# A change to a kernel

A Trainium2 kernel in Tile. Each change is traced through the code before it is run; then its result is given, and at the end why.

## The inputs

From the reference program:

~~~python
kernel_name = 'mk_pixart_resid_d2_seqx_r8_7837e1'
~~~

The reference program's inputs, by name, type and shape:

~~~text
x: float32 [16, 128, 128]
cond_1024: float32 [16, 128]
ctx_1024: float32 [16, 77, 128]
L0_xcond_attn1_wq: float32 [128, 1024]
L0_xcond_attn1_wk: float32 [128, 1024]
L0_xcond_attn1_wv: float32 [128, 1024]
L0_xcond_attn1_wo: float32 [1024, 128]
L0_xcond_attn1_bo: float32 [128]
L0_xcond_attn2_wq: float32 [128, 1024]
L0_xcond_attn2_wk: float32 [128, 1024]
L0_xcond_attn2_wv: float32 [128, 1024]
L0_xcond_attn2_wo: float32 [1024, 128]
L0_xcond_attn2_bo: float32 [128]
L0_xcond_ff_w1: float32 [128, 1024]
L0_xcond_ff_b1: float32 [1024]
L0_xcond_ff_w2: float32 [512, 128]
L0_xcond_ff_b2: float32 [128]
L0_xcond_norm1_w: float32 [128, 256]
L0_xcond_norm1_b: float32 [256]
L0_xcond_norm2_w: float32 [128, 256]
L0_xcond_norm2_b: float32 [256]
L0_xcond_norm3_w: float32 [128, 256]
L0_xcond_norm3_b: float32 [256]
L0_ffn_sg: float32 [352, 128]
L0_ffn_su: float32 [352, 128]
L0_ffn_sd: float32 [128, 352]
L0_ffn_rg: float32 [7, 352, 128]
L0_ffn_ru: float32 [7, 352, 128]
L0_ffn_rd: float32 [7, 128, 352]
L0_ffn_wr: float32 [7, 128]
L0_ffn_rb: float32 [7]
L1_xcond_q_mu: float32 [1, 1, 128]
L1_xcond_q_logsig: float32 [1, 1, 128]
L1_xcond_lnkv_g: float32 [128]
L1_xcond_lnkv_b: float32 [128]
L1_xcond_lnq_g: float32 [128]
L1_xcond_lnq_b: float32 [128]
L1_xcond_lnm_g: float32 [128]
L1_xcond_lnm_b: float32 [128]
L1_xcond_lnp_g: float32 [128]
L1_xcond_lnp_b: float32 [128]
L1_xcond_wk: float32 [128, 128]
L1_xcond_bk: float32 [128]
L1_xcond_wv: float32 [128, 128]
L1_xcond_bv: float32 [128]
L1_xcond_wq: float32 [128, 128]
L1_xcond_bq: float32 [128]
L1_xcond_wu: float32 [128, 128]
L1_xcond_bu: float32 [128]
L1_xcond_w1: float32 [128, 128]
L1_xcond_b1: float32 [128]
L1_xcond_w2: float32 [128, 128]
L1_xcond_b2: float32 [128]
L1_ffn_w_gate: float32 [128, 8]
L1_ffn_b_gate: float32 [8]
L1_ffn_W1: float32 [8, 128, 512]
L1_ffn_b1: float32 [8, 512]
L1_ffn_W2: float32 [8, 512, 128]
L1_ffn_b2: float32 [8, 128]
~~~

## The kernel

This version passes the check below. Parts that the changes do not touch are left out, as marked.

~~~python
import math
from contextlib import ExitStack
import concourse.bass as bass
import concourse.tile as tile
from concourse import mybir
from concourse._compat import with_exitstack
from concourse.ap import dram_disjoint_views
from concourse.masks import make_identity
F32 = mybir.dt.float32
I32 = mybir.dt.int32
AF = mybir.ActivationFunctionType
ALU = mybir.AluOpType
AX = mybir.AxisListType
PSUM = bass.MemoryType.PSUM
P = 128
B = 16
D = 128
NC = 77
H = 16
DH = 64
EX0 = 8
I0 = 352
EX1 = 8
M1 = 512
T_SLOTS = 3
LN_EPS = 1e-5
PARTS = ((0, 12), (12, 4))
WBUFS = 6
WT = 1156
IP = 384
def n_tiles(pairs, ne):
    return (pairs + ne * (P - 1)) // P
C_NORM = 0
C_FFB1 = 6
C_LNKV, C_LNQ, C_LNM = 14, 16, 18
C_BK, C_BV, C_BQ, C_B1S = 20, 21, 22, 23
N_COLS = 24
(R_BO1, R_BO2, R_FFB2, R_QMU, R_QLS, R_LNPG, R_LNPB, R_BU, R_B2S) = range(9)
R_COND = 9
R_SMALL = 25
N_ROWS = 25 * 128 + 23
@with_exitstack
def pixart_kernel(
    ctx: ExitStack,
    tc: tile.TileContext,
    x: bass.AP,
    ctx_tok: bass.AP,
    ctx_feat: bass.AP,
    cond_t: bass.AP,
    cols: bass.AP,
    rows: bass.AP,
    norm_w: bass.AP,
    attn_w: bass.AP,
    glu_w: bass.AP,
    moe0_w: bass.AP,
    slot_w: bass.AP,
    moe1_w: bass.AP,
    gate_w: bass.AP,
    out: bass.AP,
):
    nc = tc.nc
    V, S, G, PE = nc.vector, nc.scalar, nc.gpsimd, nc.tensor
    const = ctx.enter_context(tc.tile_pool(name="const", bufs=1))
    sm = ctx.enter_context(tc.tile_pool(name="sm", bufs=6))
    zp = ctx.enter_context(tc.tile_pool(name="zp", bufs=2))
    att_ctx = ExitStack()
    psS = att_ctx.enter_context(tc.tile_pool(name="psS", bufs=2, space=PSUM))
    psT = att_ctx.enter_context(tc.tile_pool(name="psT", bufs=2, space=PSUM))
    psM = att_ctx.enter_context(tc.tile_pool(name="psM", bufs=2, space=PSUM))
    x0 = const.tile([P, B, D], F32, name="x0")
    r = const.tile([P, B, D], F32, name="r")
    cols_sb = const.tile([P, N_COLS], F32, name="cols_sb")
    condT = const.tile([P, B], F32, name="condT")
    attc = att_ctx.enter_context(tc.tile_pool(name="attc", bufs=1))
    normw = attc.tile([P, 6, D], F32, name="normw")
    ctxT = attc.tile([P, B * NC], F32, name="ctxT")
    brow = const.tile([P, 9, D], F32, name="brow")
    srow = const.tile([P, 23], F32, name="srow")
    gluw = const.tile([P, 12, D], F32, name="gluw")
    slotw = const.tile([P, 6, D], F32, name="slotw")
    gatew = const.tile([P, 15], F32, name="gatew")
    wsh = const.tile([P, 3 * IP], F32, name="wsh")
    xr = x.rearrange("b s d -> s b d")
    dma = nc.sync.dma_start
    wpool = att_ctx.enter_context(tc.tile_pool(name="w", bufs=4))
    def load_w(src, n, name):
        t = wpool.tile([P, n], F32, name=name, tag="w")
        dma(out=t, in_=src)
        return t
    dma(out=x0[:, 0:2, :], in_=xr[:, 0:2, :])
    dma(out=cols_sb, in_=cols)
    dma(out=condT, in_=cond_t)
    dma(out=normw, in_=norm_w.rearrange("p (k d) -> p k d", d=D))
    w_att = [load_w(attn_w[0], 2048, "wa0"), load_w(attn_w[1], 2048, "wa1")]
    dma(out=brow, in_=rows[0, 0 : 9 * D].partition_broadcast(P).rearrange("p (k d) -> p k d", d=D))
    dma(out=srow, in_=rows[0, R_SMALL * D : N_ROWS].partition_broadcast(P))
    for b in range(2, B, 2):
        dma(out=x0[:, b : b + 2, :], in_=xr[:, b : b + 2, :])
    dma(out=ctxT, in_=ctx_feat)
    w_att += [load_w(attn_w[2], 2048, "wa2"), load_w(attn_w[3], 2048, "wa3")]
    dma(out=gluw, in_=glu_w.rearrange("p (k d) -> p k d", d=D))
    dma(out=gatew, in_=gate_w)
    dma(out=wsh, in_=moe0_w[0:P, :])
    dma(out=slotw, in_=slot_w.rearrange("p (k d) -> p k d", d=D))
    dram = ctx.enter_context(tc.tile_pool(name="dram", bufs=1, space=bass.MemoryType.DRAM))
    zero_sb = zp.tile([P, 4, D], F32, name="zero_sb", tag="z")
    G.memset(zero_sb, 0.0)
    def scratch(nm, nt):
        z = dram.tile([nt * P, D], F32, name=f"sorted_z{nm}")
        y = dram.tile([nt * P, D], F32, name=f"sorted_y{nm}")
        for j in range(0, nt, 4):
            n = min(4, nt - j)
            dma(out=z[j * P : (j + n) * P, :].rearrange("(k p) d -> p k d", p=P), in_=zero_sb[:, :n, :])
        return z, y
    ident = const.tile([P, P], F32, name="ident")
    make_identity(nc, ident)
    def col(i, p=P):
        return cols_sb[:p, i : i + 1]
    ada_sc = const.tile([P, 3, B], F32, name="ada_sc")
    ada_sh = const.tile([P, 3, B], F32, name="ada_sh")
    for k in range(3):
        pe = psM.tile([P, 2, B], F32, name=f"ada{k}", tag="mm")
        for j in range(2):
            PE.matmul(pe[:, j, :], lhsT=normw[:, 2 * k + j, :], rhs=condT, start=True, stop=True)
        V.tensor_scalar(ada_sc[:, k, :], pe[:, 0, :], col(C_NORM + 2 * k), 1.0, ALU.add, ALU.add)
        V.tensor_scalar(ada_sh[:, k, :], pe[:, 1, :], col(C_NORM + 2 * k + 1), None, ALU.add)
    mhalf = const.tile([P, 4], F32, name="mhalf")
    G.memset(mhalf, -0.5)
    def small(nm, tag, p, n, lane):
        return sm.tile([P, 4], F32, name=f"{tag}{nm}", tag=f"{tag}{lane}", bufs=6 if lane == "" else 2)[:p, :n]
    def rsqrt(v, p, n, nm, lane):
        y = small(nm, "y", p, n, lane)
        G.tensor_tensor(y, v, mhalf[:p, :n], ALU.pow)
        return y
    def ln_stats(src, p, n, nm, lane="", mean_of="scaled"):
        st = sm.tile([P, 4, 6], F32, name=f"st{nm}", tag=f"st{lane}", bufs=6 if lane == "" else 2)[:p, :n, :]
        for i in range(n):
            V.bn_stats(st[:, i, :], src[:, i, :])
        me, qe, mo, qo = (st[:, :, k] for k in (1, 2, 4, 5))
        dm, mean, q = (small(nm, k, p, n, lane) for k in ("dm", "mv", "qq"))
        if lane != "" and mean_of:
            G.tensor_tensor(mean, me, mo, ALU.add)
            G.tensor_scalar(mean, mean, -0.5 if mean_of == "scaled" else 0.5, None, ALU.mult)
        V.tensor_tensor(dm, me, mo, ALU.subtract)
        V.scalar_tensor_tensor(q, qe, D * LN_EPS, qo, ALU.add, ALU.add)
        V.scalar_tensor_tensor(dm, dm, 0.25, dm, ALU.mult, ALU.mult)
        V.scalar_tensor_tensor(q, q, 1.0 / D, dm, ALU.mult, ALU.add)
        rs = rsqrt(q, p, n, nm, lane)
        if lane != "":
            if mean_of == "scaled":
                G.tensor_tensor(mean, mean, rs, ALU.mult)
            return rs, mean
        V.tensor_tensor(mean, me, mo, ALU.add)
        V.tensor_scalar(mean, mean, 0.5, None, ALU.mult)
        return rs, mean
    def normalize(dst, src, rs, mean, n):
        for i in range(n):
            V.tensor_scalar(
                dst[:, i, :], src[:, i, :], mean[:, i : i + 1], rs[:, i : i + 1], ALU.subtract, ALU.mult
            )
    def scale_shift(dst, src, rs, nmr, n):
        for i in range(n):
            V.tensor_scalar(dst[:, i, :], src[:, i, :], rs[:, i : i + 1], nmr[:, i : i + 1], ALU.mult, ALU.add)
    def t_tag(g):
        return "t"
    def scale_on(dst, src, rs, n, k):
        for i in range(k):
            V.tensor_scalar(dst[:, i, :], src[:, i, :], rs[:, i : i + 1], None, ALU.mult)
        for i in range(k, n):
            S.activation(dst[:, i, :], src[:, i, :], AF.Copy, scale=rs[:, i : i + 1])
    def transpose_n(z, p, n, nm, g=0):
        t = psT.tile([P, 4, P], F32, name=f"t{nm}", tag=t_tag(g))
        for i in range(n):
            PE.transpose(t[:, i, :p], z[:, i, :], ident[:p, :p])
        return t
    def row_add(ap, k, n):
        G.tensor_tensor(ap, ap, brow[:, k, :].unsqueeze(1).to_broadcast([P, n, D]), ALU.add)
    GB = 2
    GT = GB * P
    def attn_prologue(g, ap_):
        ph, gi = divmod(g, B // GB)
        b0 = gi * GB
        rg = r[:, b0 : b0 + GB, :]
        z = zp.tile([P, 4, D], F32, name=f"za{g}", tag="z")
# ... lines 185 to 192 left out
        hT = zp.tile([P, 512], F32, name=f"ha{g}", tag="h")
# ... lines 194 to 200 left out
        nk = P if ph == 0 else NC
        kvT = hT if ph == 0 else ctxT[:, b0 * NC : (b0 + GB) * NC]
        wqk, wvo = w_att[2 * ph], w_att[2 * ph + 1]
        qT = ap_.tile([P, 8, GT], F32, name=f"q{g}", tag="q")
        kT = ap_.tile([P, 8, GT], F32, name=f"k{g}", tag="k")
        v = ap_.tile([P, GB, H, DH], F32, name=f"v{g}", tag="v")
        for dst, src, w0, n in ((qT, hT, 0, GT), (kT, kvT, 1024, GB * nk)):
            for c in range(0, 8, 2):
                pq = psM.tile([P, 2, 256], F32, name=f"pq{g}_{w0}_{c}", tag="mm")
# ... lines 210 to 213 left out
        for i in range(GB):
            for hh in range(2):
                pv = psM.tile([P, 8, DH], F32, name=f"pv{g}_{i}_{hh}", tag="mm")
# ... lines 217 to 221 left out
        return dict(ph=ph, b0=b0, nk=nk, qT=qT, kT=kT, v=v, wo=wvo, g=g)
    def scores(st, i, hg, ap_):
        nk, nm = st["nk"], f"{st['g']}_{i}_{hg}"
        ps = psS.tile([P, 2, 512], F32, name=f"s{nm}", tag="s")
# ... lines 226 to 235 left out
        mx = sm.tile([P, 2, 4], F32, name=f"mx{nm}", tag="mx")
        V.tensor_reduce(mx, pv, AX.X, ALU.max)
        e = ap_.tile([P, 2, 4, P], F32, name=f"e{nm}", tag="e", bufs=4)[:, :, :, :nk]
        V.tensor_tensor(e, pv, mx.unsqueeze(3).to_broadcast([P, 2, 4, nk]), ALU.subtract)
        S.activation(e, e, AF.Exp, scale=1.0 / math.sqrt(DH))
        ri = sm.tile([P, 2, 4], F32, name=f"ri{nm}", tag="ri")
# ... lines 242 to 245 left out
    def attend_t(st, i, hg, e, ap_):
        nk, nm = st["nk"], f"{st['g']}_{i}_{hg}"
        eT = ap_.tile([P, 2, 4, P], F32, name=f"eT{nm}", tag="eT", bufs=3)
        for par in range(2):
            t = psT.tile([P, 4, P], F32, name=f"te{nm}_{par}", tag="t")
            for j in range(4):
                PE.transpose(t[:nk, j, :], e[:, par, j, :], ident)
            (S.copy if par == 0 else V.tensor_copy)(eT[:nk, par], t[:nk])
        return eT
    def attend_v(st, i, hg, eT, oT):
        nk, nm = st["nk"], f"{st['g']}_{i}_{hg}"
        po = psM.tile([P, 4, P], F32, name=f"po{nm}", tag="mm")
        for j in range(4):
            for par in range(2):
                PE.matmul(
                    po[par * DH : (par + 1) * DH, j, :], lhsT=st["v"][:nk, i, 8 * hg + 2 * j + par, :],
                    rhs=eT[:nk, par, j, :], start=True, stop=True,
                )
        (S.copy if hg == 0 else V.tensor_copy)(oT[:, 4 * hg : 4 * hg + 4, :], po)
    def attn_project(st, i, oT):
        b = st["b0"] + i
        y = psM.tile([P, D], F32, name=f"ya{st['g']}_{i}", tag="mm")
        for c in range(8):
            PE.matmul(
                y, lhsT=oT[:, c, :], rhs=st["wo"][:, 1024 + c * D : 1024 + (c + 1) * D],
                start=(c == 0), stop=(c == 7),
            )
        V.tensor_tensor(r[:, b, :], y, r[:, b, :], ALU.add)
    def norm_t(g, nm):
        rg = r[:, 4 * g : 4 * g + 4, :]
        rs, mean = ln_stats(rg, P, 4, nm)
        z = zp.tile([P, 4, D], F32, name=f"z{nm}", tag="z")
        normalize(z, rg, rs, mean, 4)
        return transpose_n(z, P, 4, nm, g)
    def glu_prologue(g):
        t = norm_t(g, f"gl{g}")
        hT = zp.tile([P, 512], F32, name=f"hg{g}", tag="h")
# ... lines 283 to 288 left out
        rg = r[:, 4 * g : 4 * g + 4, :]
# ... lines 290 to 292 left out
    def token_major(y, lhs, rhs, n):
        for t in range(4):
            for c in range(n):
                PE.matmul(
                    y[:, t, :], lhsT=lhs(c)[:, t * P : (t + 1) * P], rhs=rhs(c),
                    start=(c == 0), stop=(c == n - 1),
                )
    NG = 2 * B // GB
    ap_ = att_ctx.enter_context(tc.tile_pool(name="att", bufs=2))
    if True:
# ... lines 303 to 307 left out
        for n, (g, i) in enumerate(units):
# ... lines 309 to 317 left out
            oT = ap_.tile([P, 8, P], F32, name=f"oT{g}_{i}", tag="oT")
# ... lines 319 to 326 left out
    psS = ctx.enter_context(tc.tile_pool(name="psS2", bufs=3, space=PSUM))
    psX = ctx.enter_context(tc.tile_pool(name="psX", bufs=1, space=PSUM))
    psT = psM = ctx.enter_context(tc.tile_pool(name="psL", bufs=1, space=PSUM))
    def t_tag(g):
        return f"mm{g}"
    def wide(nm):
        return psS.tile([P, 512], F32, name=nm, tag="s")
    ph = ctx.enter_context(tc.tile_pool(name="ph", bufs=2))
    wt = ctx.enter_context(tc.tile_pool(name="wt", bufs=WBUFS))
    rt = ctx.enter_context(tc.tile_pool(name="rt", bufs=1))
    slp = ctx.enter_context(tc.tile_pool(name="slp", bufs=1))
    ctxn = slp.tile([NC, B, D], F32, name="ctxn")
    dma(out=ctxn, in_=ctx_tok.rearrange("b n d -> n b d"))
    cb = slp.tile([P, B, D], F32, name="cb")
# ... lines 341 to 344 left out
    def glu_body(g, hT):
        u = ph.tile([P, 4, 512], F32, name=f"u{g}", tag="act")
        for c in range(4):
            ps = {}
            for j in (1, 0):
                ps[j] = wide(f"glu{g}_{c}_{j}")
                PE.matmul(ps[j], lhsT=gluw[:, 4 * j + c, :], rhs=hT, start=True, stop=True)
            ge = ph.tile([P, 512], F32, name=f"ge{g}_{c}", tag="gate")
            S.activation(ge, ps[1], AF.Gelu, bias=col(C_FFB1 + 4 + c))
            V.scalar_tensor_tensor(u[:, c, :], ps[0], col(C_FFB1 + c), ge, ALU.add, ALU.mult)
        y = psX.tile([P, 4, D], F32, name=f"yg{g}", tag="x")
        token_major(y, lambda c: u[:, c, :], lambda c: gluw[:, 8 + c, :], 4)
        rg = r[:, 4 * g : 4 * g + 4, :]
        V.tensor_tensor(rg, y, rg, ALU.add)
    def one_hot_max(lg, ne, nm, oh, lane):
        m = small(nm, "m", P, 4, lane)
        V.tensor_reduce(m, lg, AX.X, ALU.max)
        V.tensor_tensor(oh, lg, m.unsqueeze(2).to_broadcast([P, 4, ne]), ALU.is_equal)
        desc = srow[:, 23 - ne : 23].unsqueeze(1).to_broadcast([P, 4, ne])
        V.tensor_tensor(oh, oh, desc, ALU.mult)
        f = small(nm, "f", P, 4, lane)
        V.tensor_reduce(f, oh, AX.X, ALU.max)
        V.tensor_tensor(oh, oh, f.unsqueeze(2).to_broadcast([P, 4, ne]), ALU.is_equal)
        return m
    def router(i, zT, w0, ne, bias0, nm):
        pl = psM.tile([P, 4, 8], F32, name=f"pl{nm}", tag=t_tag(i))
        for t in range(4):
            PE.matmul(pl[:, t, :ne], lhsT=zT[:, t * P : (t + 1) * P], rhs=gatew[:, w0 : w0 + ne], start=True, stop=True)
        lg = sm.tile([P, 4, 8], F32, name=f"lg{nm}", tag=f"lg{i}", bufs=1)[:, :, :ne]
        V.tensor_tensor(lg, pl[:, :, :ne], srow[:, bias0 : bias0 + ne].unsqueeze(1).to_broadcast([P, 4, ne]), ALU.add)
        return lg
    before = rt.tile([P, P], F32, name="before")
    G.memset(before, 1.0)
    G.affine_select(
        out=before, in_=before, compare_op=ALU.is_gt, fill=0.0, base=0, pattern=[[1, P]], channel_multiplier=-1
    )
    ones = rt.tile([P, P], F32, name="ones")
    G.memset(ones, 1.0)
    NTM = n_tiles(2 * PARTS[0][1] * P, EX0 - 1)
    tile0 = rt.tile([P, NTM], F32, name="tile0")
    G.iota(tile0, pattern=[[P, NTM]], base=0, channel_multiplier=0, allow_small_or_imprecise_dtypes=True)
    w_issue = []
    class Routed:
        def __init__(self, kind, part, ne, nk, w, w0):
            self.nm = nm = f"{kind}{part}_"
            self.part, self.ne, self.nk, self.w, self.w0 = part, ne, nk, w, w0
            self.chained = False
            self.then = None
            self.ws = []
            self.b0, self.nb = PARTS[part]
            nb = self.nb
            self.nt = n_tiles(nk * nb * P, ne)
            self.sz, self.sy = scratch(nm, self.nt)
            self.z = self.tile([P, nb, D], "z")
            self.oh = self.tile([P, nk, nb, ne], "oh")
            self.any = self.tile([P, nb + 1, ne], "any")
            self.cum = self.tile([P, nb + 1, ne], "cum")
            self.wk = self.tile([P, nk, nb], "wk")
            V.memset(self.any[:, nb, :], 0.0)
            V.memset(self.cum[:, 0, :], 0.0)
        def tile(self, shape, tag, dt=F32):
            return rt.tile(shape, dt, name=f"{tag}{self.nm}", tag=f"{tag}{self.part}")
        def group(self, i):
            return slice(4 * i, 4 * i + 4)
        def normed(self, i, nm):
            g = self.b0 // 4 + i
            rg = r[:, 4 * g : 4 * g + 4, :]
            rs, mean = ln_stats(rg, P, 4, nm, g)
            z = self.z[:, self.group(i), :]
            scale_shift(z, rg, rs, mean, 4)
            t = transpose_n(z, P, 4, nm, g)
            zT = rt.tile([P, 512], F32, name=f"zT{nm}", tag="zT", bufs=3)
            S.copy(zT, t.rearrange("p a b -> p (a b)"))
            return zT
        def count(self, i):
            for b in range(4 * i, 4 * i + 4):
                V.tensor_tensor(self.cum[:, b + 1, :], self.cum[:, b, :], self.any[:, b, :], ALU.add)
        def sort(self):
            nm, ne, nk, nt, nb = self.nm, self.ne, self.nk, self.nt, self.nb
            pr = psM.tile([P, nb + 1, ne], F32, name=f"rank{nm}", tag=t_tag(self.b0 // 4))
            PE.matmul(pr, lhsT=before, rhs=self.any, start=True, stop=False)
            PE.matmul(pr, lhsT=ones, rhs=self.cum, start=False, stop=True)
            ci = rt.tile([P, ne], I32, name=f"ci{nm}", tag="ci")
            V.tensor_scalar(ci, pr[:, nb, :], float(P - 1), None, ALU.add)
            V.tensor_scalar(ci, ci, 7, 7, ALU.logical_shift_right, ALU.logical_shift_left)
            sc = [rt.tile([P, 16], F32, name=f"sc{nm}{k}", tag=f"sc{k}") for k in range(4)]
            for t in sc:
                V.memset(t[:, :8], 0.0)
            V.tensor_copy(sc[0][:, 8 : 8 + ne], ci)
            for k in range(3):
                V.tensor_tensor(
                    sc[k + 1][:, 8 : 8 + ne], sc[k][:, 8 : 8 + ne], sc[k][:, 8 - (1 << k) : 8 + ne - (1 << k)], ALU.add
                )
            ends, starts = sc[3][:, 8 : 8 + ne], sc[3][:, 7 : 7 + ne]
            past = rt.tile([P, NTM, 8], F32, name=f"past{nm}", tag="past")[:1, :nt, :ne]
            V.tensor_tensor(
                past, tile0[:1, :nt].unsqueeze(2).to_broadcast([1, nt, ne]),
                ends[:1].unsqueeze(1).to_broadcast([1, nt, ne]), ALU.is_ge,
            )
            te = rt.tile([1, NTM], F32, name=f"te{nm}", tag="te")[:, :nt]
            V.tensor_reduce(te, past, AX.X, ALU.add)
            self.row = self.tile([1, nt], "row", I32)
            V.tensor_scalar(te, te, float(ne - 1), float(P), ALU.min, ALU.mult)
            V.tensor_scalar(self.row, te, float(self.w0), None, ALU.add)
            at = rt.tile([P, nb, ne], F32, name=f"at{nm}", tag="at")
            V.tensor_tensor(at, pr[:, :nb, :], starts.unsqueeze(1).to_broadcast([P, nb, ne]), ALU.add)
            V.tensor_tensor(self.oh, self.oh, at.unsqueeze(1).to_broadcast([P, nk, nb, ne]), ALU.mult)
            sl = rt.tile([P, nk, nb], F32, name=f"sl{nm}", tag="sl")
            V.tensor_reduce(sl, self.oh, AX.X, ALU.add)
            self.slot = self.tile([P, nk * nb], "slot", I32)
            V.tensor_copy(self.slot, sl.rearrange("p k b -> p (k b)"))
        def weights(self):
            j = len(self.ws)
            if j == self.nt:
                if self.then:
                    self.then.weights()
                return
            w = wt.tile([P, WT], F32, name=f"w{self.nm}{j}", tag="w")
            with tc.issue_after(w_issue[-1]) if w_issue else ExitStack():
                row = nc.sync.value_load(
                    self.row[0:1, j : j + 1], min_val=self.w0, max_val=self.w0 + (self.ne - 1) * P
                )
                w_issue.append(dma(out=w[:, : self.w.shape[1]], in_=self.w[bass.ds(row, P), :]).ins)
            self.ws.append(w)
        def scatter(self):
            if not self.chained:
                for _ in range(WBUFS - 1):
                    self.weights()
            nb = self.nb
            views = dram_disjoint_views(self.sz, self.nk * nb)
            for n in range(self.nk * nb):
                G.indirect_dma_start(
                    out=views[n], out_offset=bass.IndirectOffsetOnAxis(ap=self.slot[:, n : n + 1], axis=0),
                    in_=self.z[:, n % nb, :], in_offset=None,
                )
        def tiles(self, up, down):
            nt, zs, zT, acts = self.nt, {}, {}, {}
            def turn(j, t):
                if j % 4 == 0:
                    n = min(4, nt - j)
                    zs[0] = rt.tile([P, 4, D], F32, name=f"zs{self.nm}{j}", tag="zs", bufs=3)
                    dma(
                        out=zs[0][:, :n, :],
                        in_=self.sz[j * P : (j + n) * P, :].rearrange("(k p) d -> p k d", p=P),
                    )
                PE.transpose(t, zs[0][:, j % 4, :], ident)
                zT[j] = ph.tile([P, P], F32, name=f"zTn{self.nm}{j}", tag="zTn", bufs=3)
                S.copy(zT[j], t)
            def finish(j):
                y = psX.tile([P, D], F32, name=f"yn{self.nm}{j}", tag="x")
                ys = ph.tile([P, D], F32, name=f"ys{self.nm}{j}", tag="ysn", bufs=4)
                down(self.ws[j], acts[j], y, ys)
                self.weights()
                nc.scalar.dma_start(out=self.sy[j * P : (j + 1) * P, :], in_=ys)
            turn(0, psX.tile([P, P], F32, name=f"tn{self.nm}", tag="x"))
            for j in range(nt + 1):
                steps = up(self.ws[j], zT[j], f"{self.nm}{j}") if j < nt else None
                if steps:
                    spare = next(steps)
                if j + 1 < nt:
                    turn(j + 1, spare)
                if steps:
                    acts[j] = next(steps)
                if j >= 1:
                    finish(j - 1)
        def combine(self, i):
            for b in range(4 * i, 4 * i + 4):
                for k in range(self.nk):
                    yb = ph.tile([P, D], F32, name=f"yg{self.nm}{b}_{k}", tag="ygn", bufs=4)
                    n = k * self.nb + b
                    G.indirect_dma_start(
                        out=yb, out_offset=None, in_=self.sy,
                        in_offset=bass.IndirectOffsetOnAxis(ap=self.slot[:, n : n + 1], axis=0),
                    )
                    rb = r[:, self.b0 + b, :]
                    V.scalar_tensor_tensor(rb, yb, self.wk[:, k, b : b + 1], rb, ALU.mult, ALU.add)
    def moe0_route(R, i):
        nm, gs, g = f"{R.nm}{i}", R.group(i), R.b0 // 4 + i
        zT = R.normed(i, nm)
        ne = EX0 - 1
        lg = router(g, zT, 0, ne, 0, nm)
        m1 = one_hot_max(lg, ne, f"a{nm}", R.oh[:, 0, gs, :], g)
        oh1, oh2 = R.oh[:, 0, gs, :], R.oh[:, 1, gs, :]
        lg2 = sm.tile([P, 4, 8], F32, name=f"lg2{nm}", tag=f"lg2{g}", bufs=1)[:, :, :ne]
        V.scalar_tensor_tensor(lg2, oh1, -3e38, lg, ALU.mult, ALU.add)
        m2 = one_hot_max(lg2, ne, f"b{nm}", oh2, g)
        V.tensor_tensor(R.any[:, gs, :], oh1, oh2, ALU.add)
        R.count(i)
        th = small(nm, "th", P, 4, g)
        V.tensor_tensor(th, m1, m2, ALU.subtract)
        S.activation(th, th, AF.Tanh, scale=0.5)
        V.tensor_scalar(R.wk[:, 0, gs], th, 0.5, 0.5, ALU.mult, ALU.add)
        V.tensor_scalar(R.wk[:, 1, gs], th, -0.5, 0.5, ALU.mult, ALU.add)
        return zT
    def silu_gate(a, gate, up, nm, n):
        th = ph.tile([P, 512], F32, name=f"th{nm}", tag="gate")[:, :n]
        S.activation(th, gate, AF.Tanh, scale=0.5)
        gs = ph.tile([P, 512], F32, name=f"gs{nm}", tag="gate2")[:, :n]
        V.scalar_tensor_tensor(gs, th, 1.0, gate, ALU.add, ALU.mult)
        V.scalar_tensor_tensor(a, gs, 0.5, up, ALU.mult, ALU.mult)
    def moe0_shared(R, i, zT):
        g = R.b0 // 4 + i
        a = ph.tile([P, 3, 512], F32, name=f"ma{g}", tag="act")
        for c in range(3):
            ps = [wide(f"gu{g}_{c}_{j}") for j in range(2)]
            for j in range(2):
                w = j * IP + c * P
                PE.matmul(ps[j], lhsT=wsh[:, w : w + P], rhs=zT, start=True, stop=True)
            silu_gate(a[:, c, :], ps[0], ps[1], f"s{g}_{c}", 512)
        y = psX.tile([P, 4, D], F32, name=f"ym{g}", tag="x")
        token_major(y, lambda c: a[:, c, :], lambda c: wsh[:, 2 * IP + c * D : 2 * IP + (c + 1) * D], 3)
        rg = r[:, 4 * g : 4 * g + 4, :]
        V.tensor_tensor(rg, y, rg, ALU.add)
    def moe0_up(w, zT, nm):
        ps = []
        for j in range(2):
            ps.append(wide(f"gu{nm}_{j}"))
            for c in range(3):
                k = j * IP + c * P
                PE.matmul(ps[j][:, c * P : (c + 1) * P], lhsT=w[:, k : k + P], rhs=zT, start=True, stop=True)
            if j == 0:
                yield ps[0][:, IP:]
        a = ph.tile([P, IP], F32, name=f"a{nm}", tag="acts", bufs=3)
        silu_gate(a, ps[0][:, :IP], ps[1][:, :IP], nm, IP)
        yield a
    def moe0_down(w, a, y, ys):
        for c in range(3):
            PE.matmul(
                y, lhsT=a[:, c * P : (c + 1) * P], rhs=w[:, 2 * IP + c * D : 2 * IP + (c + 1) * D],
                start=(c == 0), stop=(c == 2),
            )
        S.copy(ys, y)
    W_K, W_V, W_QT, W_U, W_1, W_2 = range(6)
    skT = slp.tile([P, B * NC], F32, name="skT")
    vu = slp.tile([NC, B, D + 1], F32, name="vu")
    slots = slp.tile([P, B, D], F32, name="slots")
    eqs = slp.tile([P, D], F32, name="eqs")
    lc = slp.tile([NC, B], F32, name="lc")
    w1g = slp.tile([P, D], F32, name="w1g")
    center = slp.tile([P, P], F32, name="center")
    b1g = slp.tile([P, 1], F32, name="b1g")
    SC = math.sqrt(D)
    def slot_context(g):
        b0, n = 4 * g, 4 * NC
        cg = ctxn[:, b0 : b0 + 4, :]
        rs, mean = ln_stats(cg, NC, 4, f"c{g}", g)
        z = zp.tile([P, 4, D], F32, name=f"zc{g}", tag="z")[:NC]
        scale_shift(z, cg, rs, mean, 4)
        t = transpose_n(z, NC, 4, f"c{g}", g)
        xT = zp.tile([P, 512], F32, name=f"hc{g}", tag="h")[:, :n]
        V.tensor_scalar(
            xT.rearrange("p (b n) -> p b n", n=NC), t[:, :, :NC], col(C_LNKV), col(C_LNKV + 1), ALU.mult, ALU.add
        )
        pk = psM.tile([P, 512], F32, name=f"pk{g}", tag=t_tag(g))
        PE.matmul(pk[:, :n], lhsT=slotw[:, W_K, :], rhs=xT, start=True, stop=True)
        kT = ph.tile([P, 512], F32, name=f"kT{g}", tag="gate2")[:, :n]
        V.tensor_scalar(kT, pk[:, :n], col(C_BK), -SC, ALU.add, ALU.mult)
        pq = psM.tile([P, 512], F32, name=f"pkq{g}", tag=t_tag(g))
        PE.matmul(pq[:, :n], lhsT=slotw[:, W_QT, :], rhs=kT, start=True, stop=True)
        kq = ph.tile([P, 512], F32, name=f"kq{g}", tag="gate")[:, :n]
        S.copy(kq, pq[:, :n])
        gq = ph.tile([P, 512], F32, name=f"gq{g}", tag="gate")[:, :n]
        V.tensor_scalar(gq, pq[:, :n], col(C_LNQ), None, ALU.mult)
        pg = psM.tile([P, 512], F32, name=f"pkg{g}", tag=t_tag(g))
        PE.matmul(pg[:, :n], lhsT=center, rhs=gq, start=True, stop=True)
        S.copy(skT[:, b0 * NC : b0 * NC + n], pg[:, :n])
        pc = psM.tile([P, 512], F32, name=f"plc{g}", tag=t_tag(g))[:NC, :4]
        for i in range(4):
            tk = slice(i * NC, (i + 1) * NC)
            PE.matmul(pc[:, i : i + 1], lhsT=kT[:, tk], rhs=col(C_BQ), start=True, stop=False)
            PE.matmul(pc[:, i : i + 1], lhsT=kq[:, tk], rhs=col(C_LNQ + 1), start=False, stop=True)
        V.tensor_copy(lc[:, b0 : b0 + 4], pc)
        pv = psM.tile([P, 512], F32, name=f"pvs{g}", tag=t_tag(g))
        PE.matmul(pv[:, :n], lhsT=slotw[:, W_V, :], rhs=xT, start=True, stop=True)
        vT = ph.tile([P, 512], F32, name=f"vT{g}", tag="gate")[:, :n]
        V.tensor_scalar(vT, pv[:, :n], col(C_BV), None, ALU.add)
        pu = psM.tile([P, 4, D], F32, name=f"pu{g}", tag=t_tag(g))
        for i in range(4):
            PE.matmul(pu[:NC, i, :], lhsT=vT[:, i * NC : (i + 1) * NC], rhs=slotw[:, W_U, :], start=True, stop=True)
        V.tensor_tensor(
            vu[:, b0 : b0 + 4, 0:D], pu[:NC], brow[:NC, R_BU, :].unsqueeze(1).to_broadcast([NC, 4, D]), ALU.add
        )
    def slot_prologue():
        G.memset(vu[:, :, D : D + 1], 1.0)
        G.tensor_tensor(cb, cb, brow[:, R_B2S, :].unsqueeze(1).to_broadcast([P, B, D]), ALU.add)
        V.tensor_scalar(center, ident, 1.0 / D, None, ALU.subtract)
        w1 = ph.tile([P, D], F32, name="w1", tag="gate")
        V.tensor_scalar(w1, slotw[:, W_1, :], col(C_LNM), None, ALU.mult)
        pw = psM.tile([P, 512], F32, name="pw1", tag=t_tag(0))[:, :D]
        PE.matmul(pw, lhsT=center, rhs=w1, start=True, stop=True)
        V.tensor_copy(w1g, pw)
        pb = psM.tile([P, 512], F32, name="pb1", tag=t_tag(0))[:, :1]
        PE.matmul(pb, lhsT=slotw[:, W_1, :], rhs=col(C_LNM + 1), start=True, stop=True)
        V.tensor_scalar(b1g, pb, col(C_B1S), None, ALU.add)
        S.activation(eqs, brow[:, R_QLS, :], AF.Exp)
        for g in range(4):
            slot_context(g)
    def slot_init(g):
        sl, rg = slots[:, 4 * g : 4 * g + 4, :], r[:, 4 * g : 4 * g + 4, :]
        rs, mean = ln_stats(rg, P, 4, f"n{g}", g)
        scale_shift(sl, rg, rs, mean, 4)
        V.tensor_tensor(sl, sl, eqs.unsqueeze(1).to_broadcast([P, 4, D]), ALU.mult)
        row_add(sl, R_QMU, 4)
    def work(g, nm, shape=(P, 512)):
        return spool.tile(list(shape), F32, name=nm, tag=f"w{g}")
    def slot_norm_t(g, nm):
        sl = slots[:, 4 * g : 4 * g + 4, :]
        rs, _ = ln_stats(sl, P, 4, nm, g, "")
        z = work(g, f"z{nm}", [P, 4, D])
        scale_on(z, sl, rs, 4, 2)
        t = transpose_n(z, P, 4, nm, g)
        hT = work(g, f"h{nm}")
        S.copy(hT, t.rearrange("p a b -> p (a b)"))
        return hT
    def slot_query(it, g):
        return slot_norm_t(g, f"q{it}_{g}")
    def slot_attend(it, g, qT):
        nm, b0 = f"{it}_{g}", 4 * g
        pl = psM.tile([P, 4, P], F32, name=f"pls{nm}", tag=t_tag(g))[:NC]
# ... lines 664 to 680 left out
    def slot_update(it, g, e):
        nm, b0 = f"{it}_{g}", 4 * g
        for h in range(2):
            pu = psM.tile([P, 2, D + 1], F32, name=f"su{nm}_{h}", tag=t_tag(g))
            for i in range(2):
                k = 2 * h + i
                PE.matmul(pu[:, i, :], lhsT=e[:, k, :], rhs=vu[:, b0 + k, :], start=True, stop=True)
            ri = small(f"{nm}_{h}", "sru", P, 2, g)
            V.reciprocal(ri, pu[:, :, D])
            for i in range(2):
                sl = slots[:, b0 + 2 * h + i, :]
                V.scalar_tensor_tensor(sl, pu[:, i, 0:D], ri[:, i : i + 1], sl, ALU.mult, ALU.add)
    def slot_mlp_in(it, g):
        hT = slot_norm_t(g, f"m{it}_{g}")
        sl = slots[:, 4 * g : 4 * g + 4, :]
        G.tensor_tensor(sl, sl, cb[:, 4 * g : 4 * g + 4, :], ALU.add)
        return hT
    def slot_mlp(it, g, hT):
        nm = f"{it}_{g}"
        sl = slots[:, 4 * g : 4 * g + 4, :]
        p1 = psM.tile([P, 512], F32, name=f"p1{nm}", tag=t_tag(g))
        PE.matmul(p1, lhsT=w1g, rhs=hT, start=True, stop=True)
        ge = work(g, f"sge{nm}")
        S.activation(ge, p1, AF.Gelu, bias=b1g)
        y = psM.tile([P, 4, D], F32, name=f"ys{nm}", tag=t_tag(g))
        yf = y.rearrange("p a d -> p (a d)")
        PE.matmul(yf, lhsT=ident, rhs=sl.rearrange("p a d -> p (a d)"), start=True, stop=False)
        for t in range(4):
            PE.matmul(y[:, t, :], lhsT=ge[:, t * P : (t + 1) * P], rhs=slotw[:, W_2, :], start=False, stop=(t == 3))
        return y
    def slot_close(it, g, y):
        nm = f"p{it}_{g}"
        rs, mean = ln_stats(y, P, 4, nm, g, "plain")
        t = work(g, f"y{nm}", [P, 4, D])
        for i in range(4):
            V.scalar_tensor_tensor(t[:, i, :], y[:, i, :], mean[:, i : i + 1], brow[:, R_LNPG, :], ALU.subtract, ALU.mult)
        for i in range(4):
            sl = slots[:, 4 * g + i, :]
            V.scalar_tensor_tensor(sl, t[:, i, :], rs[:, i : i + 1], brow[:, R_LNPB, :], ALU.mult, ALU.add)
    def moe1_route(R, i):
        nm, gs, g = f"{R.nm}{i}", R.group(i), R.b0 // 4 + i
        zT = R.normed(i, nm)
        lg = router(g, zT, 7, EX1, 7, nm)
        m = one_hot_max(lg, EX1, nm, R.oh[:, 0, gs, :], g)
        V.tensor_copy(R.any[:, gs, :], R.oh[:, 0, gs, :])
        R.count(i)
        ex = sm.tile([P, 4, 8], F32, name=f"ex{nm}", tag=f"lg2{g}", bufs=1)
        V.tensor_tensor(ex, lg, m.unsqueeze(2).to_broadcast([P, 4, EX1]), ALU.subtract)
        S.activation(ex, ex, AF.Exp)
        pm = R.wk[:, 0, gs]
        V.tensor_reduce(pm, ex, AX.X, ALU.add)
        V.reciprocal(pm, pm)
    def moe1_up(w, zT, nm):
        acts = []
        for j in range(2):
            ps = wide(f"h1{nm}_{j}")
            spare = ps[:, 3 * P :]
            for c in range(2):
                k = (2 * j + c) * P
                PE.matmul(ps[:, c * P : (c + 1) * P], lhsT=w[:, k : k + P], rhs=zT, start=True, stop=True)
            a = ph.tile([P, 2, P], F32, name=f"a{nm}_{j}", tag=f"acts{j}", bufs=3)
            for c in range(2):
                src, b1 = ps[:, c * P : (c + 1) * P], 2 * M1 + 2 * j + c
                if j == 0:
                    S.activation(a[:, c, :], src, AF.Relu, bias=w[:, b1 : b1 + 1])
                else:
                    V.tensor_scalar(a[:, c, :], src, w[:, b1 : b1 + 1], 0.0, ALU.add, ALU.max)
                acts.append(a[:, c, :])
            if j == 0:
                yield spare
        yield acts
    def moe1_down(w, a, y, ys):
        for c in range(4):
            PE.matmul(y, lhsT=a[c], rhs=w[:, M1 + c * D : M1 + (c + 1) * D], start=(c == 0), stop=(c == 3))
        V.tensor_tensor(ys, y, w[:, 2 * M1 + 4 : 2 * M1 + 4 + D], ALU.add)
    spool = ctx.enter_context(tc.tile_pool(name="sp", bufs=2))
    outr = out.rearrange("b s d -> s b d")
    def slot_turns(part, ready):
        b0, nb = PARTS[part]
        gs = range(b0 // 4, (b0 + nb) // 4)
        qs, es, hs, ys = {}, {}, {}, {}
        for it in range(T_SLOTS):
            for g in gs:
                if it == 0:
                    ready(g - b0 // 4)
                    slot_init(g)
                qs[g] = slot_query(it, g)
            for g in gs:
                es[g] = slot_attend(it, g, qs[g])
            for g in gs:
                slot_update(it, g, es[g])
                hs[g] = slot_mlp_in(it, g)
            for g in gs:
                ys[g] = slot_mlp(it, g, hs[g])
            for g in gs:
                slot_close(it, g, ys[g])
            yield
        for g in gs:
            rg = r[:, 4 * g : 4 * g + 4, :]
            V.tensor_tensor(rg, rg, slots[:, 4 * g : 4 * g + 4, :], ALU.add)
        yield
    def glu(g):
        if g < 3:
            glu_h[g + 1] = glu_prologue(g + 1)
        glu_body(g, glu_h[g])
    def sort(R, route):
        z = [route(R, i) for i in range(R.nb // 4)]
        R.sort()
        R.scatter()
        return z
    m0 = [Routed("m", p, EX0 - 1, 2, moe0_w, P) for p in range(2)]
    m1 = [Routed("n", p, EX1, 1, moe1_w, 0) for p in range(2)]
    for m in (m0, m1):
        m[0].then, m[1].chained = (m[1], True) if m is m0 else (None, False)
    for g in range(3):
        glu(g)
    zA = sort(m0[0], moe0_route)
    glu(3)
    for i in range(3):
        moe0_shared(m0[0], i, zA[i])
    zB = sort(m0[1], moe0_route)
    m0[0].tiles(moe0_up, moe0_down)
    moe0_shared(m0[1], 0, zB[0])
    m0[1].tiles(moe0_up, moe0_down)
    slot_prologue()
    sA, sB = slot_turns(0, m0[0].combine), slot_turns(1, m0[1].combine)
    for _ in range(T_SLOTS + 1):
        next(sA)
    for _ in range(T_SLOTS + 1):
        next(sB)
    for p in range(2):
        sort(m1[p], moe1_route)
        m1[p].tiles(moe1_up, moe1_down)
    for p in range(2):
        for i in range(PARTS[p][1] // 4):
            m1[p].combine(i)
            b0 = PARTS[p][0] + 4 * i
            dma(out=outr[:, b0 : b0 + 4, :], in_=r[:, b0 : b0 + 4, :])
def _layout(a):
    import numpy as np
    cat = np.concatenate
    def chunks(w):
        return cat(np.split(w, w.shape[0] // P, axis=0), axis=1)
    def column(*vs):
        return cat([v.reshape(-1, P).T for v in vs], axis=1)
    l0, l1 = "L0_xcond_", "L1_xcond_"
    cols = column(
# ... lines 828 to 830 left out
    rows = cat(
        [a[l0 + n].ravel() for n in ("attn1_bo", "attn2_bo", "ff_b2")]
        + [a[l1 + n].ravel() for n in ("q_mu", "q_logsig", "lnp_g", "lnp_b", "bu", "b2")]
        + [a["cond_1024"].ravel(), a["L0_ffn_rb"], a["L1_ffn_b_gate"], np.arange(8, 0, -1, dtype=np.float32)]
    )[None]
    attn = []
    for k in ("attn1_", "attn2_"):
        attn.append(cat([a[l0 + k + "wq"], a[l0 + k + "wk"]], axis=1))
        attn.append(cat([a[l0 + k + "wv"], chunks(a[l0 + k + "wo"])], axis=1))
    f = "L0_ffn_"
    gs = [a[f + "sg"], *a[f + "rg"]]
    us = [a[f + "su"], *a[f + "ru"]]
    ds = [a[f + "sd"], *a[f + "rd"]]
    def wide(w):
        return cat([w, np.zeros((w.shape[0], IP - I0), np.float32)], axis=1)
    moe0 = [cat([wide(g.T), wide(u.T), chunks(wide(d).T)], axis=1) for g, u, d in zip(gs, us, ds)]
    moe1 = [
        cat([w1, chunks(w2), b1.reshape(-1, P).T, np.broadcast_to(b2, (P, D))], axis=1)
        for w1, w2, b1, b2 in zip(*[a["L1_ffn_" + n] for n in ("W1", "W2", "b1", "b2")])
    ]
# ... lines 851 to 865 left out
def kernel(**inputs):
# ... lines 867 to 873 left out
    for name, v in _layout({k: _np.asarray(v) for k, v in inputs.items()}).items():
        v = _np.ascontiguousarray(v)
        arrays[f"in_{name}_dram"] = v
        args.append(nc.dram_tensor(f"in_{name}_dram", v.shape, _mybir.dt.from_np(v.dtype), kind="ExternalInput").ap())
    args.append(nc.dram_tensor("out_0_dram", (B, P, D), _mybir.dt.float32, kind="ExternalOutput").ap())
# ... lines 879 to 883 left out
~~~

## The check

Each version is built for the chip and then run in the instruction-level simulator with its race detector on. The run must end, and the outputs must be finite and agree with the reference within bounds. A version can fail by a data race, a semaphore race, a deadlock, NaN or inf, wrong values, a read of memory that it has not written, or a refusal by the build. The simulator fills memory that was never written with NaN and refuses most reads of bytes that still belong to an earlier tile. Tile gives a tile its slot at its first write; tiles of one tag take their slots in the order in which the code first writes them, while other ready work may be reordered; a deadlock over slots is found when the kernel is built.

## Change 1, to the kernel above

~~~diff
--- before.py
+++ after.py
@@ -27,6 +27,8 @@
 PARTS = ((0, 12), (12, 4))
 WBUFS = 6
 WT = 1156
+ZW = D + 2
+Y_PAD = 2 * max(nb for _, nb in PARTS) * P
 IP = 384
 def n_tiles(pairs, ne):
     return (pairs + ne * (P - 1)) // P
@@ -103,11 +105,17 @@
     dma(out=wsh, in_=moe0_w[0:P, :])
     dma(out=slotw, in_=slot_w.rearrange("p (k d) -> p k d", d=D))
     dram = ctx.enter_context(tc.tile_pool(name="dram", bufs=1, space=bass.MemoryType.DRAM))
-    zero_sb = zp.tile([P, 4, D], F32, name="zero_sb", tag="z")
+    y_row = const.tile([P, Y_PAD // P + 1], F32, name="y_row")
+    G.iota(
+        y_row, pattern=[[P, Y_PAD // P + 1]], base=0, channel_multiplier=1, allow_small_or_imprecise_dtypes=True
+    )
+    zero_sb = zp.tile([P, 4, ZW], F32, name="zero_sb", tag="zero", bufs=1)
     G.memset(zero_sb, 0.0)
+    G.tensor_copy(zero_sb[:, :, D], y_row[:, Y_PAD // P :].to_broadcast([P, 4]))
     def scratch(nm, nt):
-        z = dram.tile([nt * P, D], F32, name=f"sorted_z{nm}")
-        y = dram.tile([nt * P, D], F32, name=f"sorted_y{nm}")
+        z = dram.tile([nt * P, ZW], F32, name=f"sorted_z{nm}")
+        y = dram.tile([Y_PAD + P, D], F32, name=f"result_y{nm}")
+        dma(out=y[Y_PAD : Y_PAD + P, :], in_=zero_sb[:, 0, :D])
         for j in range(0, nt, 4):
             n = min(4, nt - j)
             dma(out=z[j * P : (j + n) * P, :].rearrange("(k p) d -> p k d", p=P), in_=zero_sb[:, :n, :])
@@ -383,6 +391,7 @@
     NTM = n_tiles(2 * PARTS[0][1] * P, EX0 - 1)
     tile0 = rt.tile([P, NTM], F32, name="tile0")
     G.iota(tile0, pattern=[[P, NTM]], base=0, channel_multiplier=0, allow_small_or_imprecise_dtypes=True)
+    parts_z = {}
     w_issue = []
     class Routed:
         def __init__(self, kind, part, ne, nk, w, w0):
@@ -395,11 +404,14 @@
             nb = self.nb
             self.nt = n_tiles(nk * nb * P, ne)
             self.sz, self.sy = scratch(nm, self.nt)
-            self.z = self.tile([P, nb, D], "z")
+            if self.nk == 2:
+                z = parts_z[part] = self.tile([P, 2, nb, ZW], "z")
+                V.tensor_copy(z[:, :, :, D], y_row[:, : 2 * nb].rearrange("p (k b) -> p k b", k=2))
+            self.z = parts_z[part]
             self.oh = self.tile([P, nk, nb, ne], "oh")
             self.any = self.tile([P, nb + 1, ne], "any")
             self.cum = self.tile([P, nb + 1, ne], "cum")
-            self.wk = self.tile([P, nk, nb], "wk")
+            self.wk = self.tile([P, nb], "wk")
             V.memset(self.any[:, nb, :], 0.0)
             V.memset(self.cum[:, 0, :], 0.0)
         def tile(self, shape, tag, dt=F32):
@@ -410,11 +422,13 @@
             g = self.b0 // 4 + i
             rg = r[:, 4 * g : 4 * g + 4, :]
             rs, mean = ln_stats(rg, P, 4, nm, g)
-            z = self.z[:, self.group(i), :]
+            z = self.z[:, 0, self.group(i), :D]
             scale_shift(z, rg, rs, mean, 4)
             t = transpose_n(z, P, 4, nm, g)
             zT = rt.tile([P, 512], F32, name=f"zT{nm}", tag="zT", bufs=3)
             S.copy(zT, t.rearrange("p a b -> p (a b)"))
+            if self.nk == 2:
+                G.tensor_copy(self.z[:, 1, self.group(i), :D], z)
             return zT
         def count(self, i):
             for b in range(4 * i, 4 * i + 4):
@@ -471,31 +485,37 @@
                 for _ in range(WBUFS - 1):
                     self.weights()
             nb = self.nb
+            self.wrote = dram_disjoint_views(self.sy, self.nt)
             views = dram_disjoint_views(self.sz, self.nk * nb)
             for n in range(self.nk * nb):
                 G.indirect_dma_start(
                     out=views[n], out_offset=bass.IndirectOffsetOnAxis(ap=self.slot[:, n : n + 1], axis=0),
-                    in_=self.z[:, n % nb, :], in_offset=None,
+                    in_=self.z[:, n // nb, n % nb, :], in_offset=None,
                 )
         def tiles(self, up, down):
-            nt, zs, zT, acts = self.nt, {}, {}, {}
+            nt, zs, zT, acts, to = self.nt, {}, {}, {}, {}
             def turn(j, t):
                 if j % 4 == 0:
                     n = min(4, nt - j)
-                    zs[0] = rt.tile([P, 4, D], F32, name=f"zs{self.nm}{j}", tag="zs", bufs=3)
+                    zs[j // 4] = rt.tile([P, 4, ZW], F32, name=f"zs{self.nm}{j}", tag="zs", bufs=3)
                     dma(
-                        out=zs[0][:, :n, :],
+                        out=zs[j // 4][:, :n, :],
                         in_=self.sz[j * P : (j + n) * P, :].rearrange("(k p) d -> p k d", p=P),
                     )
-                PE.transpose(t, zs[0][:, j % 4, :], ident)
+                    to[j // 4] = rt.tile([P, 4], I32, name=f"to{self.nm}{j}", tag="to", bufs=3)
+                    V.tensor_copy(to[j // 4][:, :n], zs[j // 4][:, :n, D])
+                PE.transpose(t, zs[j // 4][:, j % 4, :D], ident)
                 zT[j] = ph.tile([P, P], F32, name=f"zTn{self.nm}{j}", tag="zTn", bufs=3)
                 S.copy(zT[j], t)
             def finish(j):
                 y = psX.tile([P, D], F32, name=f"yn{self.nm}{j}", tag="x")
                 ys = ph.tile([P, D], F32, name=f"ys{self.nm}{j}", tag="ysn", bufs=4)
-                down(self.ws[j], acts[j], y, ys)
+                down(self.ws[j], acts[j], y, ys, zs[j // 4][:, j % 4, D + 1 : D + 2])
                 self.weights()
-                nc.scalar.dma_start(out=self.sy[j * P : (j + 1) * P, :], in_=ys)
+                G.indirect_dma_start(
+                    out=self.wrote[j], out_offset=bass.IndirectOffsetOnAxis(ap=to[j // 4][:, j % 4 : j % 4 + 1], axis=0),
+                    in_=ys, in_offset=None,
+                )
             turn(0, psX.tile([P, P], F32, name=f"tn{self.nm}", tag="x"))
             for j in range(nt + 1):
                 steps = up(self.ws[j], zT[j], f"{self.nm}{j}") if j < nt else None
@@ -508,16 +528,18 @@
                 if j >= 1:
                     finish(j - 1)
         def combine(self, i):
-            for b in range(4 * i, 4 * i + 4):
-                for k in range(self.nk):
-                    yb = ph.tile([P, D], F32, name=f"yg{self.nm}{b}_{k}", tag="ygn", bufs=4)
-                    n = k * self.nb + b
-                    G.indirect_dma_start(
-                        out=yb, out_offset=None, in_=self.sy,
-                        in_offset=bass.IndirectOffsetOnAxis(ap=self.slot[:, n : n + 1], axis=0),
-                    )
-                    rb = r[:, self.b0 + b, :]
-                    V.scalar_tensor_tensor(rb, yb, self.wk[:, k, b : b + 1], rb, ALU.mult, ALU.add)
+            g = self.b0 // 4 + i
+            for k in range(self.nk):
+                y = ph.tile([P, 4, D], F32, name=f"yg{self.nm}{i}_{k}", tag="ygn", bufs=3)
+                n = (k * self.nb + 4 * i) * P
+                dma(out=y, in_=self.sy[n : n + 4 * P, :].rearrange("(b p) d -> p b d", p=P))
+                if self.nk == 2:
+                    rg = r[:, 4 * g : 4 * g + 4, :]
+                    V.tensor_tensor(rg, rg, y, ALU.add)
+                    continue
+                for j in range(4):
+                    rb = r[:, 4 * g + j, :]
+                    V.scalar_tensor_tensor(rb, y[:, j, :], self.wk[:, 4 * i + j : 4 * i + j + 1], rb, ALU.mult, ALU.add)
     def moe0_route(R, i):
         nm, gs, g = f"{R.nm}{i}", R.group(i), R.b0 // 4 + i
         zT = R.normed(i, nm)
@@ -533,8 +555,8 @@
         th = small(nm, "th", P, 4, g)
         V.tensor_tensor(th, m1, m2, ALU.subtract)
         S.activation(th, th, AF.Tanh, scale=0.5)
-        V.tensor_scalar(R.wk[:, 0, gs], th, 0.5, 0.5, ALU.mult, ALU.add)
-        V.tensor_scalar(R.wk[:, 1, gs], th, -0.5, 0.5, ALU.mult, ALU.add)
+        for k in range(2):
+            V.tensor_scalar(R.z[:, k, gs, D + 1], th, 0.5 - k, 0.5, ALU.mult, ALU.add)
         return zT
     def silu_gate(a, gate, up, nm, n):
         th = ph.tile([P, 512], F32, name=f"th{nm}", tag="gate")[:, :n]
@@ -567,17 +589,17 @@
         a = ph.tile([P, IP], F32, name=f"a{nm}", tag="acts", bufs=3)
         silu_gate(a, ps[0][:, :IP], ps[1][:, :IP], nm, IP)
         yield a
-    def moe0_down(w, a, y, ys):
+    def moe0_down(w, a, y, ys, wk):
         for c in range(3):
             PE.matmul(
                 y, lhsT=a[:, c * P : (c + 1) * P], rhs=w[:, 2 * IP + c * D : 2 * IP + (c + 1) * D],
                 start=(c == 0), stop=(c == 2),
             )
-        S.copy(ys, y)
+        S.activation(ys, y, AF.Copy, scale=wk)
     W_K, W_V, W_QT, W_U, W_1, W_2 = range(6)
     skT = slp.tile([P, B * NC], F32, name="skT")
     vu = slp.tile([NC, B, D + 1], F32, name="vu")
-    slots = slp.tile([P, B, D], F32, name="slots")
+    slots = x0
     eqs = slp.tile([P, D], F32, name="eqs")
     lc = slp.tile([NC, B], F32, name="lc")
     w1g = slp.tile([P, D], F32, name="w1g")
@@ -727,7 +749,7 @@
         ex = sm.tile([P, 4, 8], F32, name=f"ex{nm}", tag=f"lg2{g}", bufs=1)
         V.tensor_tensor(ex, lg, m.unsqueeze(2).to_broadcast([P, 4, EX1]), ALU.subtract)
         S.activation(ex, ex, AF.Exp)
-        pm = R.wk[:, 0, gs]
+        pm = R.wk[:, gs]
         V.tensor_reduce(pm, ex, AX.X, ALU.add)
         V.reciprocal(pm, pm)
     def moe1_up(w, zT, nm):
@@ -749,7 +771,7 @@
             if j == 0:
                 yield spare
         yield acts
-    def moe1_down(w, a, y, ys):
+    def moe1_down(w, a, y, ys, _):
         for c in range(4):
             PE.matmul(y, lhsT=a[c], rhs=w[:, M1 + c * D : M1 + (c + 1) * D], start=(c == 0), stop=(c == 3))
         V.tensor_tensor(ys, y, w[:, 2 * M1 + 4 : 2 * M1 + 4 + D], ALU.add)
@@ -800,12 +822,12 @@
         moe0_shared(m0[0], i, zA[i])
     zB = sort(m0[1], moe0_route)
     m0[0].tiles(moe0_up, moe0_down)
-    moe0_shared(m0[1], 0, zB[0])
-    m0[1].tiles(moe0_up, moe0_down)
     slot_prologue()
     sA, sB = slot_turns(0, m0[0].combine), slot_turns(1, m0[1].combine)
     for _ in range(T_SLOTS + 1):
         next(sA)
+    moe0_shared(m0[1], 0, zB[0])
+    m0[1].tiles(moe0_up, moe0_down)
     for _ in range(T_SLOTS + 1):
         next(sB)
     for p in range(2):
~~~

### Trace

1. Hunks in order.
- `ZW` = 130, `Y_PAD` = 2·12·128 = 3072.
- New `y_row` [128, 25]; `zero_sb` moves to tag `zero`, 130 wide, column D filled; `sorted_z` rows 130 wide; `sy` becomes [3200, 128], last 128 rows zeroed.
- `parts_z` dict.
- `self.z` becomes [P, 2, nb, 130], shared by `m0[p]` and `m1[p]`; `wk` becomes [P, nb].
- `normed` writes `z[:, 0]`, GpSimd copies it to `z[:, 1]`.
- `scatter` makes `self.wrote` views of `sy` and scatters whole 130-wide rows; `turn` adds tag `to`; `finish` replaces the plain store by an indirect scatter.
- `combine` loads `sy` directly, tag `ygn` [P, 4, D] × 3.
- `moe0_route` writes gates into `z[..., D+1]`.
- `moe0_down` scales by that gate; `slots = x0`.
- `moe1_route` and `moe1_down` follow the new shapes.
- Part 1's `moe0_shared` and `tiles` move behind the `sA` turns.

2. Do the row numbers match? The iota gives `y_row[p, j]` = 128j + p. `z[:, k, b, D]` takes column k·nb + b, so row (k·nb + b)·128 + p. `combine` reads from `n = (k * self.nb + 4 * i) * P`. Part 0, k=0, i=0: rows 0..511. k=1, i=0: 1536..2047. k=1, i=2: 2560..3071. Part 1, k=1: 512..1023. Each (token, k) owns one slot in `sz` and so one row of `sy`; all rows read were written, all below 3072. Values up to 3199 convert exactly to int32 for `to`. The indexing agrees.

3. Is every scattered byte of `z` written? For `m0`: column D in `__init__`, `:D` by `scale_shift` and the GpSimd copy, column D+1 by the `0.5 - k` loop (0.5 and −0.5, the old factors). For `m1`, n // nb = 0: column D is the k=0 numbering from `m0`, column D+1 is a stale finite gate that `moe1_down` drops as `_`. Because `z` is the same tile, the bytes belong to it. `m1`'s weight still comes from `R.wk[:, gs]`. `m0`'s own `wk` is now neither written nor read; a slot comes at the first write, so it holds none of tags `wk0`, `wk1`.

4. `slots = x0`. No printed line after attention reads `x0`; `attn_prologue` and `glu_prologue` are partly left out, but every call to them is traced before the first `slot_init`. `slot_init` writes each group through `scale_shift` before reading it, and Tile tracks the overwrite on the one tile.

5. Slots after the reordering. `m0[0]` has nt = (3072 + 889)//128 = 30. `scatter` loads 5 weights; 30 `finish` calls load 25 more and then 5 of `m0[1]`. These 5 of `WBUFS` = 6 stay held through the `sA` turns, which take nothing from `wt`. `zB[0]` holds one of three `zT` slots; the next `zT` is written in `moe1_route`, after `moe0_shared(m0[1], 0, …)`. `zs` and `to`: at j=3, `turn(4)` opens group 1; `finish(3)` at j=4 is the last reader of group 0; `turn(8)` comes at j=7. Two of three slots suffice. `sB` calls `m0[1].combine` after `m0[1].tiles`. No cycle forms.

6. SBUF per partition, late phase, in bytes. const: 8192·2 + 96 + 64 + 4608 + 96 + 6144 + 3072 + 64 + 4608 + 512 + 384 + 32 + 128 = 36,192. zp: 4096 + 4096 + 2080 = 10,272. ph: 16,384 + 4096 + 4096 + 1536 + 2048 + 6144 + 4608 + 3072·2 = 45,056. wt: 6·4640 = 27,840. rt: 1024 + 12,480 + 4160 + 6144 + 6240 plus about 4,600 of small tiles = 34,650. slp: 8192·2 + 4928 + 8256 + 1632 = 31,200. sp: 16,384. sm: about 6,000. Total about 207,600 against roughly 208 KiB = 212,992. Growth over the passing version is about +8448 − 8192 + 2080 + 4096 + 300. It fits by some 5,000 bytes, with `slot_attend` partly left out.

7. Operand legality. The GpSimd copies touch SBUF only. `S.activation(ys, y, AF.Copy, scale=wk)` reads PSUM on ScalarE with an fp32 [P, 1] SBUF scale at element alignment. The new indirect DMAs in `finish` are issued from GpSimd, source `ys` in SBUF, offsets int32. The Trainium skill, "DMA: Bandwidth & Descriptors", demands unique destination indices within one scatter: a tile's real rows are distinct, and its pad rows are 3072 + p, one per partition. That rule is met.

8. Where do pad rows of different tiles go? `G.tensor_copy(zero_sb[:, :, D], y_row[:, Y_PAD // P :]…)` puts 3072 + p in all four k positions, and `scratch` fills every tile of `sz` from it. A pad slot at partition p of any tile therefore targets `sy` row 3072 + p. The old store wrote `sy[j*P:(j+1)*P]`, private to tile j.

9. Counting pads. `m0[0]`: 30·128 − 3072 = 768 pad slots onto 128 rows, so several tiles write the same rows whatever the routing. `m0[1]`: nt = (1024 + 889)//128 = 14, 768 pads. `m1[1]`: nt = (512 + 1016)//128 = 11 for 512 tokens, 896 pads. Only 4 of those 11 tiles can be full, so at least 7 have a pad at partition 127, and some two neighbours j, j+1 both write row 3199. In `m0[0]` the last expert's partial tile and any unused tile behind it are such neighbours as well.

10. What orders scatter j against scatter j+1? Their destinations are `self.wrote[j]` and `self.wrote[j+1]` from `dram_disjoint_views(self.sy, self.nt)`, which declares them disjoint; that call exists to remove the write-after-write edge. For `sz` the declaration is true, since slots are unique; for `sy` it is false on rows 3072..3199. The shortest indirect chain comes from `ysn` with `bufs=4`: `ys` of tile j+4 waits for scatter j to release its slot, which orders j before j+4 and leaves j+1..j+3 free. The `to` slot chain is longer still. The same DMA page of the Trainium skill states that sharing a queue or engine does not order two DMAs; only the completion semaphore does. Two writes to the same DRAM bytes remain unordered.

11. Effect on values. Nothing reads rows 3072..3199. In `m0` the pad gate is 0, so zeros are written; in `m1` finite bias terms are written. The outputs would be right. The loads in `combine` name the parent `self.sy` after all view writes, the view-then-parent form that `turn` relies on for `sz`; the body of `dram_disjoint_views` is not among the printed lines.

12. Weighing. Indexing, first writes, slots and legality close. The space margin is thin but positive, and the unused `wk` tile is a small build risk. The remaining fault is the overlap of steps 9 and 10: certain for any routing, harmless to the values, but a write-write overlap in DRAM that no wait covers. The forecast is that the race detector reports it, probably in `m0[0].tiles` and at the latest in `m1[1].tiles`; a pass would need the detector to accept the views' claim of disjointness.

Verdict before the run: it fails with a data race (chance of passing: 36 in 100).

### Result

The version failed with a data race.

~~~text
RaceCondition: Single-core race (core 0)
WRITE(result_ym0__4473) without proper synchronization with prior op WRITE(result_ym0__4473) that updates DMASW6_49 to 96, but this WRITE only waited on DMASW6_49 >= 80. Both are SDMA packets (numbered per (queue, engine) ring, over the whole run, in the order their producers registered them): prior is packet #46 on SWDGE queue 0 (qPoolDynamic) engine 13; current is packet #47 on SWDGE queue 0 (qPoolDynamic) engine 13: same ring (engine 13), but no packet from #46 up to (not including) #47 carries DMB or WB, and a bit on the later packet itself orders nothing before it. Remedy: DMB or WB on th [cut]
Prior Instruction I-6003 :  PL DMACopy wait:S[Activation_49]>=464 out=[dt.float32@result_ym0__4473_set:[[128, 3200], [1, 128]]] in=[dt.float32@ysm0_14_5985_set:[[128, 128], [1, 128]], dt.int32@tom0_12_5817_set+2:[[4, 128], [1, 1]], R[Pool_last_index_6001]] queue=qPoolDynamic mode=Copy oob_is_err=True cce_op=AluOpType.bypass single_packet=False ant_dge_precooked=False  update:S[DMASW6_49]+=16
Current Instruction I-6040 :  PL DMACopy wait:S[Activation_49]>=469 out=[dt.float32@result_ym0__4473_set:[[128, 3200], [1, 128]]] in=[dt.float32@ysm0_15_6022_set:[[128, 128], [1, 128]], dt.int32@tom0_12_5817_set+3:[[4, 128], [1, 1]], R[Pool_last_index_6038]] queue=qPoolDynamic mode=Copy oob_is_err=True cce_op=AluOpType.bypass single_packet=False ant_dge_precooked=False  update:S[DMASW7_49]+=16
~~~

## Trying a fix

Steps 8 to 10 found it. The message names scatters 14 and 15 of `m0[0]` (I-6003, I-6040), both writing `result_ym0_`; the later waits for `DMASW6_49` at 80, not 96. Each tile needs private pad rows, which also frees the other three `Routed` objects.

~~~diff
--- before.py
+++ after.py
@@ -106,17 +106,18 @@
     dma(out=slotw, in_=slot_w.rearrange("p (k d) -> p k d", d=D))
     dram = ctx.enter_context(tc.tile_pool(name="dram", bufs=1, space=bass.MemoryType.DRAM))
-    y_row = const.tile([P, Y_PAD // P + 1], F32, name="y_row")
+    y_cols = Y_PAD // P + n_tiles(Y_PAD, EX0 - 1)
+    y_row = const.tile([P, y_cols], F32, name="y_row")
     G.iota(
-        y_row, pattern=[[P, Y_PAD // P + 1]], base=0, channel_multiplier=1, allow_small_or_imprecise_dtypes=True
+        y_row, pattern=[[P, y_cols]], base=0, channel_multiplier=1, allow_small_or_imprecise_dtypes=True
     )
     zero_sb = zp.tile([P, 4, ZW], F32, name="zero_sb", tag="zero", bufs=1)
     G.memset(zero_sb, 0.0)
-    G.tensor_copy(zero_sb[:, :, D], y_row[:, Y_PAD // P :].to_broadcast([P, 4]))
     def scratch(nm, nt):
         z = dram.tile([nt * P, ZW], F32, name=f"sorted_z{nm}")
-        y = dram.tile([Y_PAD + P, D], F32, name=f"result_y{nm}")
+        y = dram.tile([Y_PAD + nt * P, D], F32, name=f"result_y{nm}")
         dma(out=y[Y_PAD : Y_PAD + P, :], in_=zero_sb[:, 0, :D])
         for j in range(0, nt, 4):
             n = min(4, nt - j)
+            G.tensor_copy(zero_sb[:, :n, D], y_row[:, Y_PAD // P + j : Y_PAD // P + j + n])
             dma(out=z[j * P : (j + n) * P, :].rearrange("(k p) d -> p k d", p=P), in_=zero_sb[:, :n, :])
         return z, y
~~~

A pad at partition p of tile j now goes to row 3072 + 128j + p, so no two scatters share a row and the views' claim is true. `y_row` grows from 25 to 54 columns, 116 bytes a partition, against about 5,000 spare. Rows reach 6911, exact in fp32. Each refill of `zero_sb` waits for the load that reads it, a tracked dependency. The risk left is a second fault in a later phase that the first run never reached. Chance of passing: 83 in 100.

The patched version passed the check.

The run confirms that private pad rows end the race; the patched version was not run on a chip. It cures the fault and keeps the change. Given up is the overlap of the initial stores: 20 refills of the one `zero_sb` buffer. The forecast says "the load that reads it"; the true reader is the store into `sorted_z`. The zeroing of `y[Y_PAD : Y_PAD + P, :]` now covers only tile 0's pad rows, which no printed line reads; by the code it could go, which was not tried.

## Why change 1 failed

The deciding rule comes from the Trainium skill, "DMA: Bandwidth & Descriptors": sharing a queue or engine does not order a later DMA's read or write after an earlier DMA's write; a wait for the earlier one's full completion count does. A declaration of disjoint views adds no such wait, so it has to be true for scatters that no other wait orders. Before the change each tile stored to its own `self.sy[j * P : (j + 1) * P, :]`. By the code only the checker objects, since `combine` reads no row above 3071 (chip not run).

The trace in hindsight. Steps 8 to 10 decided it and hold; the race came in `m0[0].tiles`, as forecast. The result settles the doubt of step 12: the views' claim does not satisfy the detector. It also shows that the build accepted the space of step 6, the unused `wk` tile and the slot order of step 5. The failing run stopped in `m0[0].tiles`, so `slots = x0`, the stale gate in `m1` and the loads in `combine` are confirmed by the patched version, which keeps them. Step 4 rested on the partly left-out prologues, step 6 on estimates and `slot_attend`, steps 10 and 11 on the unprinted `dram_disjoint_views`.

To carry over. When per-tile stores become indirect scatters through views declared disjoint, compute the destination row of padding entries too, and check that no two tiles whose scatters no wait orders share one; where nothing reads those rows the values stay right, but the race detector still reports the overlap.
